# A change to a kernel

A Trainium2 kernel in raw Bass. Each change is traced through the code before it is run; then its result is given, and at the end why.

## The inputs

From the reference program:

~~~python
kernel_name = 'mk_lm_tower_d1_tok_ids512_r4_13993b'
~~~

The reference program's inputs, by name, type and shape:

~~~text
x: int32 [2, 2048]
L0_tok_emb_table: float32 [16, 89]
L0_tok_proj_w: float32 [528, 39]
L0_tok_proj_b: float32 [39]
L0_attn_Wqkv: float32 [128, 256]
L0_attn_bqkv: float32 [256]
L0_attn_Wv: float32 [128, 2048]
L0_attn_bv: float32 [2048]
L0_attn_Wo: float32 [2048, 128]
L0_attn_bo: float32 [128]
L0_attn_lq1: float32 [16]
L0_attn_lk1: float32 [16]
L0_attn_lq2: float32 [16]
L0_attn_lk2: float32 [16]
L0_ffn_Wr: float32 [128, 4]
L0_ffn_br: float32 [4]
L0_ffn_Wgate: float32 [4, 128, 4]
L0_ffn_bgate: float32 [4, 4]
L0_ffn_W1: float32 [16, 128, 512]
L0_ffn_W3: float32 [16, 128, 512]
L0_ffn_W2: float32 [16, 512, 128]
~~~

## The kernel

This version passes the check below. Parts that the changes do not touch are left out, as marked.

~~~python
from contextlib import ExitStack
import concourse.bass as bass
import numpy as np
from concourse import mybir
F32 = mybir.dt.float32
F32R = mybir.dt.float32r
BF16 = mybir.dt.bfloat16
I32 = mybir.dt.int32
ALU = mybir.AluOpType
ACT = mybir.ActivationFunctionType
X = mybir.AxisListType.X
B, L = 2, 2048
V = 16
D = 128
# ... lines 15 to 17 left out
NF = L // HOP + 1
NK = HOP // 2 + 1
BF = B * NF
C = BF * V
CB = NF * V
RT = 88
NT = C // RT
TB = CB // RT
NC3 = 352
N3 = C // NC3
# ... lines 28 to 30 left out
VD = 2048
VC = VD // 128
G, EPG = 4, 4
E = G * EPG
# ... lines 35 to 38 left out
EPS = 1e-5
WIN = 3 * V
OT = B * L // 128
OHC = 16
STEPS = E * HC * N3
SE = HC * N3
NEG = -1.0e30
WVT_BANKS = (7, 6, 7, 6)
QK_BANKS = (0, 1, 2, 3, 4, 5)
PROJECTIONS = [(n, part) for n in range(N3) for part in (0, 2, 1, 3)]
VW_BANKS = (7, 6, 5)
IM = 64
# ... lines 51 to 58 stand in the diff
K_ALL = K_SEL + C
def shape_constants():
    k = np.zeros((128, K_ALL), np.float32)
    n = np.arange(HOP)
    window = 0.5 - 0.5 * np.cos(2 * np.pi * n / HOP)
    angle = 2 * np.pi * ((n[:, None] * np.arange(NK)[None, :]) % HOP) / HOP
    for at, part in ((0, np.cos(angle)), (IM, -np.sin(angle))):
        dft = (window[:, None] * part).astype(np.float32)
        mantissa, exponent = np.frexp(dft)
        high = np.ldexp(np.round(mantissa * 4096) / 4096, exponent).astype(np.float32)
        k[:HOP, K_DFT + at:K_DFT + at + NK] = high
        k[HOP:, K_DFT + at:K_DFT + at + NK] = dft - high
# ... lines 71 to 78 stand in the diff
    k[c // V, K_SEL + c] = 1.0
    k[96 + c % V, K_SEL + c] = 1.0
    tok = np.arange(L)
    first = tok * NF // L - 2 * (tok // 128)
    pick = (np.arange(WIN)[:, None] - V * first[None, :]).astype(np.int32)
    return k, pick
def frame_index():
    at = np.arange(NF * HOP) - HOP // 2
    at = np.abs(at)
    at = np.where(at >= L, 2 * (L - 1) - at, at)
    return at.reshape(NF, HOP)
def bucket_index():
    up = np.arange(L) * NF // L
    at = np.zeros((NF, SPAN), np.int64)
    held = np.zeros((NF, SPAN), bool)
# ... lines 94 to 99 left out
def build(nc, d, out):
    with ExitStack() as ctx:
        def sb(name, shape, dt=F32):
            return ctx.enter_context(nc.sbuf_tensor(name, shape, dt))
        def sem(name):
            return ctx.enter_context(nc.semaphore(name))
        region_a = sb("region_a", [128, 4 * C])
        region_b = sb("region_b", [128, 2 * C + VD])
        def carve(region, *shapes):
            at, views = 0, []
            for p, n in shapes:
                views.append(region[0:p, at:at + n])
                at += n
            assert at <= region.shape[1]
            return views
        whi = sb("whi", [128, 2, 3, H], F32R)
        sq, power, mag = carve(region_a, (NK, 2 * C), (NK, C), (NK, C))
        sq = sq.rearrange("k (m c) -> k m c", m=2)
        cnt1, absent, wvT = carve(region_b, (RT, C), (RT, C), (128, VD))
        oh_span = region_b[0:SPAN, 0:C]
# ... lines 120 to 131 stand in the diff
        gh = gh.rearrange("p (n c) -> p n c", n=3)
        kc = sb("kc", [128, K_ALL])
        ident = kc[:, K_ID:K_ID + 128]
        ids_wide = sb("ids_wide", [WIN, B * L], I32)
        dft = sb("dft", [2 * HOP, IM + NK], F32R)
        frame_ids = sb("frame_ids", [2 * HOP, BF], I32)
        span_ids = sb("span_ids", [SPAN, BF], I32)
        frame_f = sb("frame_f", [2 * HOP, BF])
        span_f = sb("span_f", [SPAN, BF])
        ones = sb("ones", [SPAN, RT], BF16)
        projw = sb("projw", [NK, V, DS])
        projb = sb("projb", [BF, DS])
        table = sb("table", [112, D])
        wqkv = sb("wqkv", [D, 4, 2, QD])
        bqk = sb("bqk", [D, 4])
        wv = sb("wv", [D, VD])
        wo = sb("wo", [128, VC, D])
# ... lines 149 to 155 stand in the diff
        ljunk = sb("ljunk", [RT, 2, 16])
        ldot = sb("ldot", [RT, 2])
        lexp = sb("lexp", [RT, 2])
        neglam = sb("neglam", [RT, 1])
        wrg = sb("wrg", [D, G + E])
        brg = sb("brg", [RT, G + E])
        hrow = sb("hrow", [RT, NT, D])
# ... lines 163 to 166 left out
        minus_half = sb("minus_half", [RT, NT])
        eps = sb("eps", [RT, 1])
        std1 = sb("std1", [RT, NT])
        var2 = sb("var2", [RT, NT])
# ... lines 171 to 181 left out
        h2row = hrow
        st2 = sb("st2", [RT, NT, 6])
        mv2 = sb("mv2", [RT, NT, 2])
        rstd2 = sb("rstd2", [RT, NT])
        x2row = xrow
        xhT = sb("xhT", [D, 2, C])
        x2T, h2T = xhT[:, 0, :], xhT[:, 1, :]
# ... lines 189 to 198 left out
        x2hi = sb("x2hi", [D, C], F32R)
        x2lo = sb("x2lo", [D, C], F32R)
        xshi = sb("xshi", [D, 2, N3, NC3], F32R)
        xslo = sb("xslo", [D, 2, N3, NC3], F32R)
        q_parts = (x2hi, x2lo)
        k_high, k_low = ([r[:, m, :, :].rearrange("k n c -> k (n c)") for m in range(2)] for r in (xshi, xslo))
# ... lines 205 to 209 left out
        yT = xT
        oh_out = ids_wide[:, :].bitcast(F32)
        yw = wo[0:WIN, 0:8, :].rearrange("p (s t) n -> p s t n", s=2)
# ... lines 213 to 221 stand in the diff
        y_seeded tws_done xs_done xs_split x2hi_done x2lo_done h1_done h3_done silu_done gh_done ghi_done glo_done y_done
        w_split act_own hb_ready y_saved yw_done yw_saved og_done ow_saved oh_done""".split()
        s = {n: sem(n) for n in names}
# ... lines 225 to 231 left out
        def _(sp):
            sp.dma_start(frame_ids[:, :], d["frame_ids"]).then_inc(s["ids_in"], 16)
            sp.dma_start(kc[:, 0:K_EARLY], d["kc"][:, 0:K_EARLY]).then_inc(s["early_in"], 16)
            sp.dma_start(kc[:, K_EARLY:K_ALL], d["kc"][:, K_EARLY:K_ALL]).then_inc(s["sel_in"], 16)
            sp.dma_start(projw[:, :, :], d["proj_w"].rearrange("(k v) o -> k v o", v=V)).then_inc(s["proj_in"], 16)
            sp.dma_start(projb[:, :], d["proj_b"].partition_broadcast(BF)).then_inc(s["projb_in"], 16)
            sp.wait_ge(s["table_clear"], 1)
            sp.dma_start(table[96:96 + V, 0:DE], d["emb"]).then_inc(s["emb_in"], 16)
            sp.dma_start(wo[:, :, :], d["wo"].rearrange("(c p) n -> p c n", p=128)).then_inc(s["wo_in"], 16)
# ... lines 241 to 246 left out
            sp.wait_ge(s["wvT_done"], 4)
            sp.dma_start(pick, d["pick"]).then_inc(s["pick_in"], 16)
# ... lines 249 to 261 left out
        def _(pool):
            pool.memset(table[:, :], 0.0).then_inc(s["table_clear"], 1)
            pool.memset(ones[:, :], 1.0).then_inc(s["ones_set"], 1)
            pool.wait_ge(s["early_in"], 16)
            pool.tensor_copy(dft[:, :], kc[:, K_DFT:K_DFT + IM + NK]).then_inc(s["dft_ready"], 1)
# ... lines 267 to 278 stand in the diff
                .then_inc(s["hb_ready"], 1)
            def split_weights(e, slot):
                for m in range(3):
# ... lines 282 to 287 left out
                    if m == 0:
                        pool.tensor_tensor(hi, src, zero[:, 0:1].unsqueeze(2).to_broadcast([128, HC, 128]),
                                           ALU.add).then_inc(s["whi_done"], 1)
                    else:
                        pool.tensor_copy(hi, src).then_inc(s["whi_done"], 1)
                    pool.wait_ge(s["whi_done"], e * 3 + (m + 1))
                    last = pool.tensor_tensor(lo, src, hi, ALU.subtract)
                last.then_inc(s["w_split"], 1)
            def split_columns(e, slot):
                for c in range(N3):
                    pool.wait_ge(s["half_set"], 1)
                    pool.wait_ge(s["xs_done"], e * N3 + (c + 1))
                    pool.tensor_copy(xshi[:, slot, c, :], xs[:, c, :]).then_inc(s["xshi_done"], 1)
                    pool.wait_ge(s["xshi_done"], e * N3 + (c + 1))
                    pool.tensor_tensor(xslo[:, slot, c, :], xs[:, c, :], xshi[:, slot, c, :],
                                       ALU.subtract).then_inc(s["xs_split"], 1)
# ... lines 304 to 320 stand in the diff
                    pool.wait_ge(s["y_done"], pair * (2 * SE) + (slot - 1) * SE)
                    split_weights(pair * 2 + slot, slot)
                    split_columns(pair * 2 + slot, slot)
        @block.scalar
        def _(act):
            act.dma_start(span_ids[:, :], d["span_ids"]).then_inc(s["spans_in"], 16)
            act.dma_start(bvr[:, :], d["bv"].rearrange("(c p) -> c p", p=128)).then_inc(s["bv_in"], 16)
            act.dma_start(wv[:, :], d["wv"]).then_inc(s["wv_in"], 16)
            act.wait_ge(s["eps_set"], 1)
            act.activation(std1[:, 0:1], eps[:, :], ACT.Sqrt).then_inc(s["act_own"], 1)
            act.wait_ge(s["spec_done"], 1)
            for m in range(2):
                act.activation(sq[:, m, :].rearrange("k (n c) -> k n c", n=N3),
                               ps[m * IM:m * IM + NK, 0:N3, 0:NC3], ACT.Square).then_inc(s["sq_done"], 1)
            act.wait_ge(s["power_ready"], 1)
            act.activation(mag[:, :], power[:, :], ACT.Sqrt).then_inc(s["mag_done"], 1)
            for i in range(2):
                act.dma_start(wqkv[:, :, i, :], d["wqkv"].rearrange("k (m n) -> k m n", m=4)).then_inc(s["wqkv_in"], 16)
# ... lines 339 to 342 left out
            for i, n in enumerate(("lq1", "lk1", "lq2", "lk2")):
                act.dma_start(lqk[:, i, :], d[n].partition_broadcast(RT)).then_inc(s["lam_in"], 16)
            act.dma_start(wrg[:, 0:G], d["wr"]).then_inc(s["router_in"], 16)
            act.dma_start(wrg[:, G:].rearrange("k (g e) -> k g e", g=G),
                          d["wgate"].rearrange("g k e -> k g e")).then_inc(s["router_in"], 16)
            act.dma_start(brg[:, 0:G], d["br"].partition_broadcast(RT)).then_inc(s["rbias_in"], 16)
            act.dma_start(brg[:, G:], d["bgate"].rearrange("g e -> (g e)").partition_broadcast(RT)).then_inc(s["rbias_in"], 16)
            act.dma_start(ids_wide[:, :], d["ids"].rearrange("b l -> (b l)").partition_broadcast(WIN)).then_inc(s["idswide_in"], 16)
            def save_wvT(g):
                act.wait_ge(s["wvT_done"], g + 1)
                act.activation(wvT[:, 4 * g:4 * g + 4, :], ps[:, WVT_BANKS[g], :].rearrange("p (t n) -> p t n", t=4),
                               ACT.Copy).then_inc(s["wvT_saved"], 1)
            save_wvT(0)
            save_wvT(1)
            for g in range(3):
                act.wait_ge(s["hrow_done"], g + 1)
                act.activation(hrow[:, 4 * g:4 * g + 4, :], ps[0:RT, g, :].rearrange("p (t n) -> p t n", t=4),
# ... lines 360 to 370 stand in the diff
            act.activation(lexp[:, :], ldot[:, :], ACT.Exp).then_inc(s["lexp_done"], 1)
            for n in range(N3):
                act.wait_ge(s["xT_done"], n + 1)
                act.activation(xT[:, n * NC3:(n + 1) * NC3], ps[:, 3 + n, 0:NC3], ACT.Copy).then_inc(s["xT_saved"], 1)
            act.wait_ge(s["bqk_in"], 32)
            for i, (n, part) in enumerate(PROJECTIONS):
# ... lines 377 to 386 left out
                                   scale=SCALE, accum_out=den[:, t, m:m + 1]).then_inc(s["exp_done"], 1)
            def save_turned(r):
                act.wait_ge(s["xh_done"], r + 1)
# ... lines 390 to 395 stand in the diff
                    exponentials(t + 1)
                act.wait_ge(s["difT_done"], t + 1)
# ... lines 398 to 414 stand in the diff
                           ps[0:3 * E, 3:5, 0:CB // 2].bitcast(BF16), ACT.Copy).then_inc(s["twT_saved"], 1)
            def silu(step, k):
                act.wait_ge(s["h1_done"], step + 1)
                act.activation(act_h[:, k % 2, :], ps[:, 3 + 2 * (k % 2), 0:NC3], ACT.Silu).then_inc(s["silu_done"], 1)
# ... lines 419 to 424 stand in the diff
                    silu(pair * (2 * SE) + (k + 1), k + 1)
                    high(pair * (2 * SE) + k, k)
            for k in range(2 * SE):
# ... lines 428 to 430 left out
            for g in range(OT // 4):
# ... lines 432 to 434 left out
                act.activation(ow[:, g % 4, :, :], ps[:, 3 + g % 2, :].rearrange("p (t n) -> p t n", t=4),
                               ACT.Copy).then_inc(s["ow_saved"], 1)
        @block.tensor
        def _(pe):
            mm = pe.matmul
            pe.wait_ge(s["dft_ready"], 1)
# ... lines 441 to 445 left out
            pe.wait_ge(s["ones_set"], 1)
            for n in range(N3):
                last = mm(ps[0:RT, 3 + n, 0:NC3], ones[:, :], oh_span[:, n * NC3:(n + 1) * NC3],
# ... lines 449 to 452 left out
            pe.transpose(ps[:, 6, 0:VC], bvr[:, :], ident[0:VC, 0:VC]).then_inc(s["bvT_done"], 1)
            def turn_wv(g):
                if g == 1:
                    pe.wait_ge(s["bvT_saved"], 1)
                if g >= 2:
                    pe.wait_ge(s["wvT_saved"], g - 1)
                for c in range(4 * g, 4 * g + 4):
# ... lines 460 to 474 stand in the diff
                last = mm(ps[0:RT, t // 4, (t % 4) * D:(t % 4 + 1) * D],
                          kc[0:112, K_SEL + t * RT:K_SEL + (t + 1) * RT], table[:, :], start=True, stop=True)
                if t % 4 == 3:
# ... lines 478 to 498 stand in the diff
                    pe.wait_ge(s["hrow_saved"], 3)
                if i >= 6:
# ... lines 501 to 508 stand in the diff
                    if t == 4:
                        pe.wait_ge(s["bvo_saved"], 1)
                    last = mm(ps[0:RT, VW_BANKS[t // 4], (t % 4) * D:(t % 4 + 1) * D], xT[:, t * RT:(t + 1) * RT],
# ... lines 512 to 514 left out
            def scores(t):
                b = t // TB
                for m in range(2):
                    if t >= 1:
                        pe.wait_ge(s["sc_saved"], 2 * t - 1 + m)
                    rows = slice(t * RT, (t + 1) * RT)
                    for j in range(2):
                        keys = slice(b * CB + j * KH, b * CB + (j + 1) * KH)
                        o = ps[0:RT, 2 * m + j, 0:KH]
                        mm(o, q_parts[m][:, rows], k_high[m][:, keys], start=True, stop=False)
                        last = mm(o, q_parts[m][:, rows], k_low[m][:, keys], start=False, stop=True)
                    last.then_inc(s["sc_done"], 1)
            def turn_back(r):
                if r >= 1:
                    pe.wait_ge(s["xh_saved"], r)
                pe.wait_ge(s["x2_ready"], 2 * r + 2)
                for i, rows in enumerate((x2row, h2row)):
                    for u in range(2):
# ... lines 533 to 542 stand in the diff
                last.then_inc(s["pv_done"], 1)
            pe.wait_ge(s["qklo_done"], 4 * N3)
            scores(0)
            values()
            scores(1)
            for t in range(NT):
# ... lines 549 to 552 left out
                if t == 0:
                    pe.wait_ge(s["vw_saved"], 3)
                pe.wait_ge(s["dif_ready"], t + 1)
                for j in range(TB):
# ... lines 557 to 573 stand in the diff
            pe.wait_ge(s["tw_ready"], 1)
            for t in range(NT):
                last = pe.transpose(ps[0:3 * E, 3 + t // TB, 0:CB // 2].bitcast(BF16)[:, (t % TB) * RT:(t % TB + 1) * RT],
                                    tw3[:, t, :], ident16[0:RT, 0:RT])
            last.then_inc(s["twT_done"], 1)
            def spread(e, n):
                mm(ps[:, 7, 0:NC3], rep[:, bass.ds(e, 1), :].rearrange("k a n -> k (a n)"), twT[:, n * NC3:(n + 1) * NC3],
                   start=True, stop=True).then_inc(s["tws_done"], 1)
            def hidden(step, k, e):
                slot, j, n = (k // SE) % 2, (k % SE) // N3, k % N3
# ... lines 584 to 589 left out
                cols = slice(n * NC3, (n + 1) * NC3)
# ... lines 591 to 593 left out
                mm(o, whi[:, slot, 0, c], x2lo[:, cols], start=False, stop=True).then_inc(s["h1_done"], 1)
                if j == 0:
                    pe.wait_ge(s["xs_split"], e * N3 + (n + 1))
# ... lines 597 to 599 left out
                mm(o, whi[:, slot, 1, c], xslo[:, slot, n, :], start=False, stop=True).then_inc(s["h3_done"], 1)
            def back(step, k):
# ... lines 602 to 608 left out
                mm(o, whi[:, slot, 2, c], glo[:, k % 3, :], start=False, stop=True,
                   skip_group_check=True).then_inc(s["y_done"], 1)
            def pair_steps(base, e0, last):
                for k in range(2 * SE):
# ... lines 613 to 615 left out
                    e_in, r = divmod(k, SE)
                    if r in (1, 3, 5) and not (last and e_in == 1):
                        n = (r - 1) // 2
                        pe.wait_ge(s["xs_done"], (e0 + (e_in + 1)) * N3 + n)
                        spread(e0 + (e_in + 1), n)
            pe.wait_ge(s["twT_saved"], 1)
            pe.wait_ge(s["rep_ready"], 1)
            for n in range(N3):
# ... lines 624 to 630 stand in the diff
                pair_steps(pair * (2 * SE), pair * 2, False)
            pair_steps(STEPS - 2 * SE, E - 2, True)
            def windows(g):
                if g >= 2:
                    pe.wait_ge(s["yw_saved"], g - 1)
                for t in range(4):
                    tile = 4 * g + t
                    b, i = divmod(tile, OT // B)
                    at = b * CB + 2 * V * i
                    last = pe.transpose(ps[0:WIN, 5 + g % 2, t * D:(t + 1) * D], yT[:, at:at + WIN], ident)
# ... lines 641 to 650 left out
            pe.wait_ge(s["y_saved"], N3)
# ... lines 652 to 658 left out
        def _(dve):
            made = [0]
            def link(ins):
                made[0] += 1
                ins.then_inc(s["own"], 1)
                dve.wait_ge(s["own"], made[0])
# ... lines 665 to 668 left out
            dve.tensor_tensor(oh_frame[:, :].rearrange("n (f v) -> n f v", v=V),
                              frame_f[:, :].unsqueeze(2).to_broadcast([2 * HOP, BF, V]),
                              vid.to_broadcast([2 * HOP, BF, V]), ALU.is_equal).then_inc(s["ohf_ready"], 1)
            dve.wait_ge(s["spans_in"], 16)
            link(dve.tensor_tensor(span_f[:, :], span_ids[:, :], kc[0:SPAN, K_PAD:K_PAD + BF], ALU.add))
            dve.tensor_tensor(oh_span[:, :].rearrange("n (f v) -> n f v", v=V),
                              span_f[:, :].unsqueeze(2).to_broadcast([SPAN, BF, V]),
                              vid[0:SPAN].to_broadcast([SPAN, BF, V]), ALU.is_equal).then_inc(s["ohs_ready"], 1)
            dve.wait_ge(s["bvT_done"], 1)
            dve.tensor_copy(bvT[:, :], ps[:, 6, 0:VC]).then_inc(s["bvT_saved"], 1)
            dve.wait_ge(s["sq_done"], 2)
            dve.tensor_tensor(power[:, :], sq[:, 0, :], sq[:, 1, :], ALU.add).then_inc(s["power_ready"], 1)
            dve.wait_ge(s["cnt_done"], 1)
            counts = ps[0:RT, 3:6, 0:NC3]
            dve.tensor_scalar(cnt1[:, :].rearrange("p (n c) -> p n c", n=N3), counts, 1.0, None, ALU.max)\
               .then_inc(s["cnt_saved"], 1)
            dve.tensor_scalar(absent[:, :].rearrange("p (n c) -> p n c", n=N3), counts, 0.0, NEG, ALU.is_equal, ALU.mult)\
               .then_inc(s["cnt_saved"], 1)
            dve.wait_ge(s["enc_done"], 1)
            dve.wait_ge(s["projb_in"], 16)
            dve.wait_ge(s["table_clear"], 1)
            dve.tensor_tensor(table[0:BF, DE:D], ps[0:BF, 0, 0:DS], projb[:, :], ALU.add).then_inc(s["table_ready"], 1)
            def h_statistics(g):
# ... lines 692 to 697 left out
                last.then_inc(s["var1_ready"], 1)
            def h_normalize(g):
                dve.wait_ge(s["std1_ready"], g + 1)
                link(dve.reciprocal(rstd1[:, 4 * g:4 * g + 4], std1[:, 4 * g:4 * g + 4]))
                for t in range(4 * g, 4 * g + 4):
                    dve.tensor_scalar(xrow[:, t, :], hrow[:, t, :], mv1[:, t, 0:1], rstd1[:, t:t + 1],
                                      ALU.subtract, ALU.mult).then_inc(s["xrow_ready"], 1)
# ... lines 705 to 709 left out
            h_normalize(2)
            dve.wait_ge(s["lam_in"], 64)
            for i in range(2):
                dve.tensor_tensor_reduce(out=ljunk[:, i, :], in0=lqk[:, 2 * i, :], in1=lqk[:, 2 * i + 1, :], scale=1.0,
# ... lines 714 to 720 stand in the diff
                                          op0=ALU.mult, op1=ALU.add))
            for i, (n, part) in enumerate(PROJECTIONS):
                cols = slice(n * NC3, (n + 1) * NC3)
                rows = slice(QD, 128) if part < 2 else slice(0, 128)
# ... lines 725 to 727 left out
                dve.scalar_tensor_tensor(out=lo[rows, cols], in0=ps[rows, QK_BANKS[i % 6], 0:NC3],
                                         scalar=bqk[rows, part:part + 1], in1=hi[rows, cols],
                                         op0=ALU.add, op1=ALU.subtract).then_inc(s["qklo_done"], 1)
            def weigh_max(t):
                b = t // TB
                keys = slice(b * CB, (b + 1) * CB)
# ... lines 734 to 742 left out
                for m in range(2):
                    dve.wait_ge(s["sc_saved"], 2 * t + m + 1)
                    dve.tensor_scalar(nmx[:, t, m:m + 1], mx[:, t, m:m + 1], -SCALE, None, ALU.mult)\
                       .then_inc(s["nmx_ready"], 1)
            def difference(t):
                dve.wait_ge(s["exp_done"], 2 * t + 2)
                link(dve.reciprocal(rden[:, t, :], den[:, t, :]))
                link(dve.scalar_tensor_tensor(out=ratio[:, t:t + 1], in0=den[:, t, 0:1], scalar=neglam[:, 0:1],
                                              in1=rden[:, t, 1:2], op0=ALU.mult, op1=ALU.mult))
                dve.scalar_tensor_tensor(out=e_m[:, t % 2, 0, :], in0=e_m[:, t % 2, 1, :], scalar=ratio[:, t:t + 1],
                                         in1=e_m[:, t % 2, 0, :], op0=ALU.mult, op1=ALU.add).then_inc(s["dif_ready"], 1)
            def residual(t):
                dve.wait_ge(s["pv_done"], t + 1)
                if t == 0:
# ... lines 757 to 778 stand in the diff
            dve.wait_ge(s["bvo_saved"], 1)
            for g in range(3):
                dve.wait_ge(s["vw_done"], g + 1)
                dve.tensor_tensor(vw[:, 4 * g:4 * g + 4, :], ps[0:RT, VW_BANKS[g], :].rearrange("p (t n) -> p t n", t=4),
                                  bvo[:, :].unsqueeze(1).to_broadcast([RT, 4, D]), ALU.add).then_inc(s["vw_saved"], 1)
            dve.wait_ge(s["lexp_done"], 3)
            link(dve.tensor_tensor(neglam[:, :], lexp[:, 1:2], lexp[:, 0:1], ALU.subtract))
            link(dve.tensor_scalar(neglam[:, :], neglam[:, :], -LAM0, None, ALU.add))
            for t in range(NT):
                if t + 1 < NT:
                    weigh_max(t + 1)
# ... lines 790 to 806 stand in the diff
            S4 = [RT, NG, 4, 4]
            dve.tensor_tensor(lg[:, :, :], lg[:, :, :], lmx[:, :].unsqueeze(2).to_broadcast(S3),
                              ALU.subtract).then_inc(s["lexp2_ready"], 1)
            dve.wait_ge(s["lexp2_done"], 1)
# ... lines 811 to 824 stand in the diff
                                          op0=ALU.is_equal, op1=ALU.mult))
            dve.tensor_reduce(p1[:, :], top1[:, :, :], X, ALU.add)
            link(dve.tensor_reduce(p2[:, :], top2[:, :, :], X, ALU.add))
            link(dve.tensor_tensor(keep2[:, :], p1[:, :], p2[:, :], ALU.add))
            link(dve.tensor_scalar(keep2[:, :], keep2[:, :], 0.9, None, ALU.is_le))
            link(dve.tensor_tensor(p2[:, :], p2[:, :], keep2[:, :], ALU.mult))
            dve.tensor_tensor(top2[:, :, :], top2[:, :, :], keep2[:, :].unsqueeze(2).to_broadcast(S3), ALU.mult)
            link(dve.scalar_tensor_tensor(out=p1[:, :], in0=p1[:, :], scalar=1e-9, in1=p2[:, :], op0=ALU.add, op1=ALU.add))
            link(dve.reciprocal(p1[:, :], p1[:, :]))
            link(dve.tensor_tensor(rn[:, :, :], top1[:, :, :], top2[:, :, :], ALU.add))
            link(dve.tensor_tensor(rn[:, :, :], rn[:, :, :], p1[:, :].unsqueeze(2).to_broadcast(S3), ALU.mult))
            of = rn[:, :, :].rearrange("p (t a) e -> p t a e", t=NT)
            link(dve.tensor_scalar(rn[:, :, :].rearrange("p (t a) e -> p t a e", t=NT)[:, :, 0, :], of[:, :, 0, :],
                                   float(G) ** -0.5, None, ALU.mult))
# ... lines 839 to 848 left out
            def scale_columns(e, n):
                dve.wait_ge(s["tws_done"], e * N3 + (n + 1))
                if not (isinstance(e, int) and e == 0):
                    dve.wait_ge(s["xs_split"], (e - 1) * N3 + (n + 1))
                dve.tensor_tensor(xs[:, n, :], x2T[:, n * NC3:(n + 1) * NC3], ps[:, 7, 0:NC3],
                                  ALU.mult).then_inc(s["xs_done"], 1)
            def gate(step, k):
                dve.wait_ge(s["silu_done"], step + 1)
                dve.wait_ge(s["h3_done"], step + 1)
                dve.tensor_tensor(gh[:, k % 3, :], act_h[:, k % 2, :], ps[:, 4 + 2 * (k % 2), 0:NC3],
                                  ALU.mult).then_inc(s["gh_done"], 1)
            def low(step, k):
                dve.wait_ge(s["ghi_done"], step + 1)
                dve.tensor_tensor(glo[:, k % 3, :], gh[:, k % 3, :], ghi[:, k % 3, :],
                                  ALU.subtract).then_inc(s["glo_done"], 1)
            def pair_steps(base, e0, last):
                for k in range(2 * SE):
# ... lines 866 to 868 left out
                    e_in, r = divmod(k, SE)
                    if r in (2, 4, 6) and not (last and e_in == 1):
                        scale_columns(e0 + (e_in + 1), (r - 2) // 2)
                    if last and k < OHC:
                        pick_classes(k)
            def pick_classes(i):
                at = i * (B * L // OHC)
                dve.tensor_tensor(oh_out[:, at:at + B * L // OHC], ids_wide[:, at:at + B * L // OHC],
# ... lines 877 to 884 stand in the diff
            pair_steps(STEPS - 2 * SE, E - 2, True)
            for n in range(N3):
                dve.wait_ge(s["y_done"], STEPS)
# ... lines 888 to 894 left out
_INS = {
    "emb": "L0_tok_emb_table", "proj_w": "L0_tok_proj_w", "proj_b": "L0_tok_proj_b", "wqkv": "L0_attn_Wqkv",
    "bqkv": "L0_attn_bqkv", "wv": "L0_attn_Wv", "bv": "L0_attn_bv", "wo": "L0_attn_Wo", "bo": "L0_attn_bo",
# ... lines 898 to 923 left out
~~~

## The check

Each version is built for the chip and then run in the instruction-level simulator with its race detector on. The run must end, and the outputs must be finite and agree with the reference within bounds. A version can fail by a data race, a semaphore race, a deadlock, NaN or inf, wrong values, a read of memory that it has not written, or a refusal by the build. The simulator fills memory that was never written with NaN and refuses most reads of bytes that still belong to an earlier tile. The race detector takes semaphore waits and drains, with what follows from them, as order. Queue order serves between TensorE's matmuls and transposes, except in the row-tile case below; on another engine it does not order a compute instruction's write after an earlier compute instruction's read, whatever the distance. It also counts as data races, when nothing orders them, two engines on one PSUM bank and 32-partition quadrant, reads included; two matmuls from different row tiles of one tiling mode into one bank and quadrant; and two Pool instructions in which different Q7 cores both read or both write the same 16 partitions, the cores being counted from each operand's start partition. A wait on an engine's compute instruction covers its earlier compute instructions. Most reads of SBUF or PSUM bytes last written under another tensor's name are refused, padding included.

## Change 1, to the kernel above

~~~diff
--- before.py
+++ after.py
@@ -51,8 +51,8 @@
 K_DFT = 0
 K_VID = K_DFT + IM + NK
 K_PAD = K_VID + V
-K_TIE = K_PAD + BF
-K_REP = K_TIE + EPG * EPG
+K_BEHIND = K_PAD + BF
+K_REP = K_BEHIND + EPG
 K_EARLY = K_REP + E
 K_ID = K_EARLY
 K_SEL = K_ID + 128
@@ -71,8 +71,7 @@
     k[:, K_VID:K_VID + V] = np.arange(V)
     _, held = bucket_index()
     k[:SPAN, K_PAD:K_PAD + BF] = np.tile(np.where(held, 0.0, 100.0), (B, 1)).T
-    i, j = np.divmod(np.arange(EPG * EPG), EPG)
-    k[:, K_TIE:K_TIE + EPG * EPG] = j < i
+    k[:, K_BEHIND:K_BEHIND + 3] = (3, 2, 1)
     k[:3 * E, K_REP:K_REP + E] = (np.arange(3 * E)[:, None] % E) == np.arange(E)[None, :]
     k[:, K_ID:K_ID + 128] = np.eye(128)
     c = np.arange(C)
@@ -120,12 +119,15 @@
         oh_span = oh_span.bitcast(BF16)[:, 0:C]
         wvT = wvT.rearrange("p (c n) -> p c n", c=VC)
         oh_frame = whi[:, 0, :, :].rearrange("p m h -> p (m h)")[:, 0:C]
+        bvw = region_a[:, 0:VD].rearrange("p (c n) -> p c n", c=VC)
         s_m, e_m = carve(region_a, (RT, 4 * CB), (RT, 4 * CB))
         s_m, e_m = (r.rearrange("p (b m c) -> p b m c", b=2, m=2) for r in (s_m, e_m))
         NG = NT * (1 + G)
-        lg, pr, rank, top1, top2, rn, gt, eq = carve(region_b, *[(RT, NG * 4)] * 6, *[(RT, NG * 16)] * 2)
-        lg, pr, rank, top1, top2, rn = (r.rearrange("p (g e) -> p g e", e=4) for r in (lg, pr, rank, top1, top2, rn))
-        gt, eq = (r.rearrange("p (g i j) -> p g i j", i=4, j=4) for r in (gt, eq))
+        lg, pr, rank, part2, part3, top1, top2, rn, *wins = carve(region_b, *[(RT, NG * 4)] * 8,
+                                                                  *[(RT, NG * (4 + off)) for off in (1, 2, 3)])
+        lg, pr, rank, part2, part3, top1, top2, rn = (r.rearrange("p (g e) -> p g e", e=4)
+                                                      for r in (lg, pr, rank, part2, part3, top1, top2, rn))
+        wins = [(w.rearrange("p (g e) -> p g e", g=NG), off) for off, w in enumerate(wins, 1)]
         xs, act_h, gh = carve(region_a, (D, C), (128, 2 * NC3), (128, 3 * NC3))
         xs = xs.rearrange("p (n c) -> p n c", n=N3)
         act_h = act_h.rearrange("p (n c) -> p n c", n=2)
@@ -149,7 +151,7 @@
         bvr = sb("bvr", [VC, 128])
         bvT = sb("bvT", [128, VC])
         wvo = sb("wvo", [D, D])
-        bvo1 = sb("bvo1", [D, RT])
+        ones_f = sb("ones_f", [128, RT])
         bvo = sb("bvo", [RT, D])
         bo = sb("bo", [RT, D])
         lqk = sb("lqk", [RT, 4, 16])
@@ -213,9 +215,9 @@
         ow = wv[:, :].rearrange("p (s t n) -> p s t n", s=4, t=4)
         ps = ctx.enter_context(nc.psum_tensor("ps", [128, 8, 512], F32))
         names = """ids_in early_in spans_in sel_in proj_in projb_in emb_in wqkv_in bqk_in wv_in wo_in bv_in bo_in
-        lam_in router_in rbias_in pick_in idswide_in table_clear zero_set twT_clear ones_set half_set var1_ready eps_set dft_ready std1_ready var2_ready rstd2_ready whi_done xshi_done own rep_ready id16_ready power_ready cnt_saved bvo_saved
+        lam_in router_in rbias_in pick_in idswide_in table_clear zero_set twT_clear ones_set half_set var1_ready eps_set dft_ready std1_ready st2_ready mv2_ready var2_ready rstd2_ready whi_done xshi_done own rep_ready id16_ready power_ready cnt_saved bvo_saved
         ohf_ready ohs_ready spec_done sq_done mag_done enc_done table_ready hrow_done hrow_saved
-        wvT_done wvT_saved bvT_done bvT_saved wvo_done wvo_saved bvo1_saved bvob_done
+        wvT_done wvT_saved bvT_done bvT_saved wvo_done wvo_saved onesf_set pool_own bvob_done
         cnt_done ln_done xrow_ready xT_done xT_saved qk_done qkhi_done qklo_done vw_done vw_saved lexp_done
         sc_done sc_saved nmx_ready exp_done dif_ready difT_done difT_saved pv_done h2_ready x2_ready
         xh_done xh_saved logit_done logit_saved lexp2_ready lexp2_done tw_ready twT_done twT_saved
@@ -267,12 +269,23 @@
             pool.memset(twT[:, :], 0.0).then_inc(s["twT_clear"], 1)
             pool.memset(zero[:, :], 0.0).then_inc(s["zero_set"], 1)
             pool.memset(eps[:, :], EPS).then_inc(s["eps_set"], 1)
+            pool.memset(ones_f[:, :], 1.0).then_inc(s["onesf_set"], 1)
             pool.memset(minus_half[:, :], -0.5).then_inc(s["half_set"], 1)
             pool.wait_ge(s["half_set"], 1)
             pool.tensor_copy(rep[:, :, :], kc[:, K_REP:K_REP + E].unsqueeze(2).to_broadcast([128, E, 128]))\
                 .then_inc(s["rep_ready"], 1)
             pool.wait_ge(s["sel_in"], 16)
             pool.tensor_copy(ident16[:, :], ident).then_inc(s["id16_ready"], 1)
+            pool.wait_ge(s["wo_in"], 16)
+            pool.wait_ge(s["bvT_saved"], 1)
+            pool.wait_ge(s["mag_done"], 1)
+            pool.tensor_tensor(bvw[:, :, :], wo[:, :, :], bvT[:, :].unsqueeze(2).to_broadcast([128, VC, D]),
+                               ALU.mult).then_inc(s["pool_own"], 1)
+            n, made = VC // 2, 1
+            while n:
+                pool.wait_ge(s["pool_own"], made)
+                pool.tensor_tensor(bvw[:, 0:n, :], bvw[:, 0:n, :], bvw[:, n:2 * n, :], ALU.add).then_inc(s["pool_own"], 1)
+                n, made = n // 2, made + 1
             pool.wait_ge(s["bo_in"], 16)
             pool.wait_ge(s["xrow_ready"], NT)
             pool.tensor_tensor(hb[:, :, :], hrow[:, :, :], bo[:, :].unsqueeze(1).to_broadcast([RT, NT, D]), ALU.add)\
@@ -304,17 +317,21 @@
             for e in range(2):
                 pool.wait_ge(w_in[e], 48)
                 split_weights(e, e)
-            for b in range(B):
-                tiles = slice(b * TB, (b + 1) * TB)
-                pool.wait_ge(s["var2_ready"], b + 1)
-                pool.tensor_tensor(rstd2[:, tiles], var2[:, tiles], minus_half[:, tiles], ALU.pow)\
+            def low_part(r):
+                cols = slice(r * 2 * RT, (r + 1) * 2 * RT)
+                pool.wait_ge(s["x2hi_done"], r + 1)
+                pool.tensor_tensor(x2lo[:, cols], x2T[:, cols], x2hi[:, cols], ALU.subtract).then_inc(s["x2lo_done"], 1)
+            for t in range(NT):
+                pool.wait_ge(s["mv2_ready"], t + 1)
+                pool.tensor_tensor(var2[:, t:t + 1], mv2[:, t, 1:2], eps[:, :], ALU.add).then_inc(s["var2_ready"], 1)
+                pool.wait_ge(s["var2_ready"], t + 1)
+                pool.tensor_tensor(rstd2[:, t:t + 1], var2[:, t:t + 1], minus_half[:, t:t + 1], ALU.pow)\
                     .then_inc(s["rstd2_ready"], 1)
-            for b in range(B):
-                cols = slice(b * CB, (b + 1) * CB)
-                pool.wait_ge(s["x2hi_done"], b + 1)
-                pool.tensor_tensor(x2lo[:, cols], x2T[:, cols], x2hi[:, cols], ALU.subtract).then_inc(s["x2lo_done"], 1)
-            for e in range(2):
-                split_columns(e, e)
+                if t >= 4 and t % 2 == 0:
+                    low_part(t // 2 - 2)
+            low_part(4)
+            low_part(5)
+            split_columns(1, 1)
             with pool.Fori(1, E // 2) as pair:
                 for slot in range(2):
                     pool.wait_ge(w_in[slot], pair * 48 + 48)
@@ -360,11 +377,11 @@
                                ACT.Copy).then_inc(s["hrow_saved"], 1)
             act.wait_ge(s["act_own"], 1)
             for g in range(3):
+                if g:
+                    save_wvT(1 + g)
                 act.wait_ge(s["var1_ready"], g + 1)
                 act.activation(std1[:, 4 * g:4 * g + 4], mv1[:, 4 * g:4 * g + 4, 1], ACT.Sqrt,
                                bias=eps[:, 0:1]).then_inc(s["std1_ready"], 1)
-            save_wvT(2)
-            save_wvT(3)
             act.wait_ge(s["cnt_saved"], 2)
             act.activation(weight[:, :], cnt1[:, :], ACT.Ln).then_inc(s["ln_done"], 1)
             act.wait_ge(s["lexp_done"], 2)
@@ -390,6 +407,9 @@
                 act.activation(xhT[:, :, r * 2 * RT:(r + 1) * 2 * RT],
                                ps[:, 7, 0:4 * RT].rearrange("p (m c) -> p m c", m=2),
                                ACT.Copy).then_inc(s["xh_saved"], 1)
+                cols = slice(r * 2 * RT, (r + 1) * 2 * RT)
+                act.wait_ge(s["xh_saved"], r + 1)
+                act.activation(x2hi[:, cols], x2T[:, cols], ACT.Copy).then_inc(s["x2hi_done"], 1)
             exponentials(0)
             for t in range(NT):
                 if t + 1 < NT:
@@ -398,17 +418,13 @@
                 if t >= 1:
                     act.wait_ge(s["pv_done"], t)
                 act.activation(difT[:, :, :], ps[0:RT, 4:6, 0:3 * RT], ACT.Copy).then_inc(s["difT_saved"], 1)
-                if t >= NT - 3:
-                    save_turned(t - (NT - 3))
-            for b in range(B):
-                if b == 1:
-                    for r in range(3, 6):
-                        save_turned(r)
-                act.wait_ge(s["xh_saved"], 3 * (b + 1))
-                act.activation(x2hi[:, b * CB:(b + 1) * CB], x2T[:, b * CB:(b + 1) * CB], ACT.Copy)\
-                   .then_inc(s["x2hi_done"], 1)
+                if t >= 4 and t % 2 == 0:
+                    save_turned(t // 2 - 2)
+            save_turned(4)
+            save_turned(5)
             act.wait_ge(s["lexp2_ready"], 1)
             act.activation(pr[:, :, :], lg[:, :, :], ACT.Exp).then_inc(s["lexp2_done"], 1)
+            act.activation(std1[:, 0:1], eps[:, :], ACT.Silu)
             act.wait_ge(s["twT_done"], 1)
             act.wait_ge(s["twT_clear"], 1)
             act.activation(twT[0:3 * E, :].rearrange("e (m c) -> e m c", m=2),
@@ -419,6 +435,9 @@
             def high(step, k):
                 act.wait_ge(s["gh_done"], step + 1)
                 act.activation(ghi[:, k % 3, :], gh[:, k % 3, :], ACT.Copy).then_inc(s["ghi_done"], 1)
+            for n in range(N3):
+                act.wait_ge(s["xs_done"], n + 1)
+                act.activation(xshi[:, 0, n, :], xs[:, n, :], ACT.Copy).then_inc(s["xshi_done"], 1)
             silu(0, 0)
             with act.Fori(0, E // 2 - 1) as pair:
                 for k in range(2 * SE):
@@ -460,15 +479,15 @@
                     last = pe.transpose(ps[:, WVT_BANKS[g], (c % 4) * 128:(c % 4 + 1) * 128],
                                         wv[:, c * 128:(c + 1) * 128], ident)
                 last.then_inc(s["wvT_done"], 1)
+            pe.wait_ge(s["wv_in"], 16)
+            turn_wv(0)
+            turn_wv(1)
             pe.wait_ge(s["proj_in"], 16)
             pe.wait_ge(s["mag_done"], 1)
             by_id = mag[:, :].rearrange("k (f v) -> k v f", v=V)
             for v in range(V):
                 last = mm(ps[0:BF, 0, 0:DS], by_id[:, v, :], projw[:, v, :], start=(v == 0), stop=(v == V - 1))
             last.then_inc(s["enc_done"], 1)
-            pe.wait_ge(s["wv_in"], 16)
-            turn_wv(0)
-            turn_wv(1)
             pe.wait_ge(s["emb_in"], 16)
             pe.wait_ge(s["table_ready"], 1)
             for t in range(NT):
@@ -478,21 +497,17 @@
                     last.then_inc(s["hrow_done"], 1)
             turn_wv(2)
             turn_wv(3)
+            pe.wait_ge(s["wo_in"], 16)
+            pe.wait_ge(s["wvT_saved"], 4)
+            for c in range(VC):
+                last = mm(ps[:, 7, 0:D], wvT[:, c, :], wo[:, c, :], start=(c == 0), stop=(c == VC - 1))
+            last.then_inc(s["wvo_done"], 1)
             pe.wait_ge(s["cnt_saved"], 2)
             for t in range(NT):
                 pe.wait_ge(s["xrow_ready"], t + 1)
                 last = pe.transpose(ps[:, 3 + t // 4, (t % 4) * RT:(t % 4 + 1) * RT], xrow[:, t, :], ident[0:RT, 0:RT])
                 if t % 4 == 3:
                     last.then_inc(s["xT_done"], 1)
-            pe.wait_ge(s["wo_in"], 16)
-            pe.wait_ge(s["wvT_saved"], 4)
-            for c in range(VC):
-                mm(ps[:, 7, 0:D], wvT[:, c, :], wo[:, c, :], start=(c == 0), stop=(c == VC - 1))
-            for c in range(VC):
-                last = mm(ps[:, 7, 256:257], wo[:, c, :], bvT[:, c:c + 1], start=False, stop=(c == VC - 1),
-                          skip_group_check=True)
-            last.then_inc(s["wvo_done"], 1)
-            pe.wait_ge(s["wqkv_in"], 32)
             for i, (n, part) in enumerate(PROJECTIONS):
                 pe.wait_ge(s["xT_saved"], 1 if i < 4 else N3)
                 if i == 0:
@@ -501,8 +516,9 @@
                     pe.wait_ge(s["qklo_done"], i - 5)
                 mm(ps[:, QK_BANKS[i % 6], 0:NC3], wqkv[:, part, :, :].rearrange("k a n -> k (a n)"),
                    xT[:, n * NC3:(n + 1) * NC3], start=True, stop=True).then_inc(s["qk_done"], 1)
-            pe.wait_ge(s["bvo1_saved"], 1)
-            mm(ps[0:RT, 6, 0:D], bvo1[:, :], ident, start=True, stop=True).then_inc(s["bvob_done"], 1)
+            pe.wait_ge(s["onesf_set"], 1)
+            pe.wait_ge(s["pool_own"], 5)
+            mm(ps[0:RT, 6, 0:D], ones_f[:, :], bvw[:, 0, :], start=True, stop=True).then_inc(s["bvob_done"], 1)
             def values():
                 pe.wait_ge(s["wvo_saved"], 1)
                 for t in range(NT):
@@ -533,10 +549,20 @@
                         last = pe.transpose(ps[:, 7, (2 * i + u) * RT:(2 * i + u + 1) * RT], rows[:, 2 * r + u, :],
                                             ident[0:RT, 0:RT])
                 last.then_inc(s["xh_done"], 1)
+            def logits(r):
+                pe.wait_ge(s["router_in"], 32)
+                pe.wait_ge(s["xh_saved"], r + 1)
+                pe.wait_ge(s["h2_ready"], NT if r >= 4 else 2 * r + 4)
+                for t in (2 * r, 2 * r + 1):
+                    last = mm(ps[0:RT, 6, 256 + t * (G + E):256 + (t + 1) * (G + E)], x2T[:, t * RT:(t + 1) * RT], wrg[:, :],
+                              start=True, stop=True)
+                last.then_inc(s["logit_done"], 1)
             def times_values(t):
                 pe.wait_ge(s["difT_saved"], t + 1)
                 if t >= 1:
                     pe.wait_ge(s["h2_ready"], t)
+                if t >= 4 and t % 2 == 0:
+                    logits(t // 2 - 2)
                 for j in range(TB):
                     last = mm(ps[0:RT, 6, 0:D], difT[:, j // 3, (j % 3) * RT:(j % 3 + 1) * RT], vw[:, (t // TB) * TB + j, :],
                               start=(j == 0), stop=(j == TB - 1))
@@ -557,17 +583,13 @@
                     last = pe.transpose(ps[0:RT, 4 + j // 3, (j % 3) * RT:(j % 3 + 1) * RT],
                                         e_m[:, t % 2, 0, j * RT:(j + 1) * RT], ident[0:RT, 0:RT])
                 last.then_inc(s["difT_done"], 1)
-                if t >= NT - 3:
-                    turn_back(t - (NT - 3))
+                if t >= 4 and t % 2 == 0:
+                    turn_back(t // 2 - 2)
             times_values(NT - 1)
-            for r in range(3, 6):
-                turn_back(r)
-            pe.wait_ge(s["router_in"], 32)
-            pe.wait_ge(s["xh_saved"], 6)
-            for t in range(NT):
-                last = mm(ps[0:RT, 5, t * (G + E):(t + 1) * (G + E)], x2T[:, t * RT:(t + 1) * RT], wrg[:, :],
-                          start=True, stop=True)
-            last.then_inc(s["logit_done"], 1)
+            turn_back(4)
+            turn_back(5)
+            logits(4)
+            logits(5)
             for n in range(N3):
                 mm(ps[:, n, 0:NC3], ident, h2T[:, n * NC3:(n + 1) * NC3], start=True, stop=True)
             pe.wait_ge(s["id16_ready"], 1)
@@ -624,7 +646,7 @@
                 if n:
                     pe.wait_ge(s["xs_done"], n)
                 spread(0, n)
-            pe.wait_ge(s["x2lo_done"], B)
+            pe.wait_ge(s["x2lo_done"], NT // 2)
             hidden(0, 0, 0)
             hidden(1, 1, 0)
             with pe.Fori(0, E // 2 - 1) as pair:
@@ -714,7 +736,6 @@
                                          scalar=0.0, op0=ALU.mult, op1=ALU.add,
                                          accum_out=ldot[:, i:i + 1]).then_inc(s["lexp_done"], 1)
             dve.wait_ge(s["wvo_done"], 1)
-            dve.tensor_copy(bvo1[:, :], ps[:, 7, 256:257].to_broadcast([D, RT])).then_inc(s["bvo1_saved"], 1)
             dve.tensor_copy(wvo[:, :], ps[:, 7, 0:D]).then_inc(s["wvo_saved"], 1)
             dve.wait_ge(s["ln_done"], 1)
             link(dve.scalar_tensor_tensor(out=weight[:, :], in0=weight[:, :], scalar=1.0 / SCALE, in1=absent[:, :],
@@ -757,22 +778,17 @@
                     dve.wait_ge(s["hb_ready"], 1)
                 dve.scalar_tensor_tensor(out=h2row[:, t, :], in0=ps[0:RT, 6, 0:D], scalar=rden[:, t, 0:1], in1=hb[:, t, :],
                                          op0=ALU.mult, op1=ALU.add).then_inc(s["h2_ready"], 1)
-            def statistics(b):
-                tiles = range(b * TB, (b + 1) * TB)
-                dve.wait_ge(s["h2_ready"], (b + 1) * TB)
-                for t in tiles:
-                    last = dve.bn_stats(st2[:, t, :], h2row[:, t, :])
-                link(last)
-                for t in tiles:
-                    last = dve.bn_aggr(mv2[:, t, :], st2[:, t, :])
-                link(last)
-                dve.tensor_scalar(var2[:, b * TB:(b + 1) * TB], mv2[:, b * TB:(b + 1) * TB, 1], EPS, None,
-                                  ALU.add).then_inc(s["var2_ready"], 1)
-            def normalize(b):
-                dve.wait_ge(s["rstd2_ready"], b + 1)
-                for t in range(b * TB, (b + 1) * TB):
-                    dve.tensor_scalar(x2row[:, t, :], h2row[:, t, :], mv2[:, t, 0:1], rstd2[:, t:t + 1],
-                                      ALU.subtract, ALU.mult).then_inc(s["x2_ready"], 1)
+            def statistics(t):
+                dve.wait_ge(s["h2_ready"], t + 1)
+                dve.bn_stats(st2[:, t, :], h2row[:, t, :]).then_inc(s["st2_ready"], 1)
+                if t >= 1:
+                    normalize(t - 1)
+                dve.wait_ge(s["st2_ready"], t + 1)
+                dve.bn_aggr(mv2[:, t, :], st2[:, t, :]).then_inc(s["mv2_ready"], 1)
+            def normalize(t):
+                dve.wait_ge(s["rstd2_ready"], t + 1)
+                dve.tensor_scalar(x2row[:, t, :], h2row[:, t, :], mv2[:, t, 0:1], rstd2[:, t:t + 1],
+                                  ALU.subtract, ALU.mult).then_inc(s["x2_ready"], 1)
             dve.wait_ge(s["bvob_done"], 1)
             dve.tensor_copy(bvo[:, :], ps[0:RT, 6, 0:D]).then_inc(s["bvo_saved"], 1)
             weigh_max(0)
@@ -790,17 +806,18 @@
                 difference(t)
                 if t >= 1:
                     residual(t - 1)
-                if t == TB + 1:
-                    statistics(0)
-                if t == TB + 2:
-                    normalize(0)
+                    statistics(t - 1)
             residual(NT - 1)
-            statistics(1)
-            normalize(1)
-            dve.wait_ge(s["logit_done"], 1)
+            statistics(NT - 1)
+            normalize(NT - 1)
+            for w, off in wins:
+                last = dve.memset(w[:, :, :], 0.0)
+            link(last)
+            link(dve.tensor_copy(wins[2][0][:, :, 0:3], kc[0:RT, K_BEHIND:K_BEHIND + 3].unsqueeze(1).to_broadcast([RT, NG, 3])))
+            dve.wait_ge(s["logit_done"], NT // 2)
             dve.wait_ge(s["rbias_in"], 32)
             by_tile = lg[:, :, :].rearrange("p (t a) e -> p t (a e)", t=NT)
-            link(dve.tensor_tensor(by_tile, ps[0:RT, 5, 0:NT * (G + E)].rearrange("p (t a) -> p t a", t=NT),
+            link(dve.tensor_tensor(by_tile, ps[0:RT, 6, 256:256 + NT * (G + E)].rearrange("p (t a) -> p t a", t=NT),
                                    brg[:, :].unsqueeze(1).to_broadcast([RT, NT, G + E]), ALU.add))
             link(dve.tensor_reduce(lmx[:, :], lg[:, :, :], X, ALU.max))
             S3 = [RT, NG, 4]
@@ -811,14 +828,14 @@
             link(dve.tensor_reduce(lsum[:, :], pr[:, :, :], X, ALU.add))
             link(dve.reciprocal(lsum[:, :], lsum[:, :]))
             link(dve.tensor_tensor(pr[:, :, :], pr[:, :, :], lsum[:, :].unsqueeze(2).to_broadcast(S3), ALU.mult))
-            p_i = pr[:, :, :].unsqueeze(3).to_broadcast(S4)
-            p_j = pr[:, :, :].unsqueeze(2).to_broadcast(S4)
-            front = kc[0:RT, K_TIE:K_TIE + 16].rearrange("p (i j) -> p i j", i=4).unsqueeze(1).to_broadcast(S4)
-            dve.tensor_tensor(gt[:, :, :, :], p_j, p_i, ALU.is_gt)
-            link(dve.tensor_tensor(eq[:, :, :, :], p_j, p_i, ALU.is_equal))
-            link(dve.tensor_tensor(eq[:, :, :, :], eq[:, :, :, :], front, ALU.mult))
-            link(dve.tensor_tensor(gt[:, :, :, :], gt[:, :, :, :], eq[:, :, :, :], ALU.add))
-            link(dve.tensor_reduce(rank[:, :, :], gt[:, :, :, :], X, ALU.add))
+            for w, off in wins:
+                last = dve.tensor_tensor(w[:, :, off:4], pr[:, :, 0:4 - off], pr[:, :, off:4], ALU.is_ge)
+            link(last)
+            for (w, off), o in zip(wins, (rank, part2, part3)):
+                last = dve.tensor_tensor(o[:, :, :], w[:, :, 0:4], w[:, :, off:off + 4], ALU.subtract)
+            link(last)
+            link(dve.tensor_tensor(rank[:, :, :], rank[:, :, :], part2[:, :, :], ALU.add))
+            link(dve.tensor_tensor(rank[:, :, :], rank[:, :, :], part3[:, :, :], ALU.add))
             dve.scalar_tensor_tensor(out=top1[:, :, :], in0=rank[:, :, :], scalar=0.0, in1=pr[:, :, :],
                                      op0=ALU.is_equal, op1=ALU.mult)
             link(dve.scalar_tensor_tensor(out=top2[:, :, :], in0=rank[:, :, :], scalar=1.0, in1=pr[:, :, :],
@@ -877,8 +894,15 @@
                                   pick[:, at % L:at % L + B * L // OHC], ALU.is_equal).then_inc(s["oh_done"], 1)
             dve.wait_ge(s["pick_in"], 16)
             dve.wait_ge(s["idswide_in"], 16)
-            for n in range(N3):
-                scale_columns(0, n)
+            def low_columns(n):
+                dve.wait_ge(s["xshi_done"], n + 1)
+                dve.tensor_tensor(xslo[:, 0, n, :], xs[:, n, :], xshi[:, 0, n, :], ALU.subtract).then_inc(s["xs_split"], 1)
+            scale_columns(0, 0)
+            scale_columns(0, 1)
+            low_columns(0)
+            scale_columns(0, 2)
+            low_columns(1)
+            low_columns(2)
             gate(0, 0)
             with dve.Fori(0, E // 2 - 1) as pair:
                 pair_steps(pair * (2 * SE), pair * 2, False)
~~~

### Trace

1. The hunks in order.
- Constants: K_TIE (16 columns) becomes K_BEHIND (4 columns), holding (3, 2, 1).
- Carving: `bvw` in `region_a`; `part2`, `part3` and three `wins` in `region_b` replace `gt` and `eq`.
- Buffers: `ones_f` [128, RT] replaces `bvo1` [D, RT].
- Semaphores: `st2_ready`, `mv2_ready`, `onesf_set` and `pool_own` are added; `bvo1_saved` goes.
- Pool: `ones_f` memset, bias product and folding, per-tile var2/rstd2, `low_part`, only `split_columns(1, 1)`.
- ACT: `save_wvT(2)` and `(3)` move into the std1 loop; x2hi per tile pair; a Silu into std1; xshi slot 0.
- PE: `turn_wv(0)`, `turn_wv(1)` and the wvo product move earlier; the block before PROJECTIONS loses lines; bvo comes from `ones_f` and `bvw`; logits go to bank 6 from column 256.
- DVE: per-tile statistics, new ranking, `low_columns`.

2. Constants. HOP is left out; `frame_ids` has 2*HOP partitions and C must divide by 88, which fits HOP = 64: NF = 33, BF = 66, C = 1056, NT = 12, TB = 6, NG = 60. `region_b` holds 2112 + 2048 = 4160 words. The new carve is 8*240 + 60*(5+6+7) = 3000 words, so it fits. `ones_f` costs 352 B as `bvo1` did, and `kc` shrinks by 48 B.

3. Does `bvw` tread on live data? It takes words 0..2047 of `region_a`, where `sq` lies (0..2111). `power` reads `sq`, ACT makes `mag` after `power_ready`, and Pool has `pool.wait_ge(s["mag_done"], 1)`. `mag` starts at word 3168, outside. The next user, `s_m`, is filled by `weigh_max(0)`, after DVE waits `bvob_done`; PE waits `pool_own` at 5 before that product. The folds are n = 8, 4, 2, 1: four adds plus the product make 5. Each waits for its predecessor. The sum over c, then over partitions through ones, is bv times wo. Closed.

4. Is the ranking right? `w[off+e]` holds p[e] >= p[e+off]. The difference `w[i] - w[i+off]` counts elements in front that beat or tie i, minus elements behind that i beats or ties. The constants 3, 2, 1 (0 for i = 3) in `wins[2]` add the count of elements behind. For i = 0: 3 minus its three wins. For i = 3: three possible losses and zeros at indices 4, 5, 6. The memsets, copy and compares are separated by `link`. `wins` spans words 1920..2999 over `absent` and `wvT`; the DVE chain has passed `wvo_done` and used `absent` under `link`. Closed.

5. PE order for wv. `turn_wv(1)` waits `bvT_saved`, made by DVE before it needs the encoder. `turn_wv(2)` needs `wvT_saved` 1 and `turn_wv(3)` needs 2; ACT runs `save_wvT(0)` and `(1)` ahead of hrow. The wvo product needs `wvT_saved` 4. ACT reaches `save_wvT(3)` after `var1_ready` 2, which depends on hrow, not on the xT transposes. The order of the left-out statistics lines cannot introduce a need for xT, since xT comes from xrow. The wvo product overwrites bank 7 only after all four saves. No cycle appears.

6. What waits left with the removed PE block? The old lines in front of PROJECTIONS were wo_in, wvT_saved, the wvo products and `pe.wait_ge(s["wqkv_in"], 32)`. The first two waits reappear higher up. The `wqkv_in` wait is among the minus lines and has no plus line anywhere. The printed loop is now complete: `pe.wait_ge(s["xT_saved"], 1 if i < 4 else N3)`, at i = 0 `hrow_saved` 3, at i >= 6 `qklo_done`, then `mm(..., wqkv[:, part, :, :]..., xT...)`.

7. Does another wait cover the wqkv load? ACT issues two DMAs into `wqkv`, i = 0 and 1, each adding 16 to `wqkv_in`. `xT_saved` comes from ACT activations issued later on that queue; that orders the issue of the DMAs, not their landing. ACT later waits `bqk_in` 32, another pair of transfers. The Trainium skill's page on DMA: Bandwidth & Descriptors says that only the full completion count shows a DMA's data landed, and that transfers through one queue are not ordered. So `wo_in` or `wv_in` prove nothing for `wqkv`, and ACT's wait for `bqk_in` stands behind the xT copies that raise `xT_saved`. Left-out PE lines before the spectral and count products stand ahead of `mag_done`, after which ACT issues these loads; a wait there would stall on its own product, since mag needs those spectral products. Left-out lines elsewhere can hold no added wait, as the diff shows every addition. On the printed lines the first projection reads `wqkv` unordered with two DMA writes: a race for the detector.

8. Slot 0 columns. ACT writes xshi 1..3; DVE waits each and raises `xs_split` 1..3. Pool's `split_columns(1, 1)` waits `xs_done` 4, which DVE raises after `low_columns(2)`, so its increments 4.. on `xshi_done` and `xs_split` follow the first three. `scale_columns(1, n)` waits `xs_split` n + 1 before overwriting xs. DVE's order scale 0, scale 1, low 0, scale 2, low 1, low 2 matches PE's spread waits. Closed.

9. Per-tile tail. `turn_back(0)` at t = 4 needs x2_ready 2; DVE ran normalize(1) inside statistics(2) at t = 3. At t = 10, x2_ready 8 comes from statistics(8) at t = 9. Pool's `low_part(0)` follows rstd2 of tile 4, and waits for ACT's `save_turned(0)`, which needs no later rstd2. Logits end at column 256 + 240 = 496 of bank 6; `h2_ready` 2r + 4 equals the t already reached, so DVE is not reading the bank then and no accumulation group is open. The Silu write to std1 follows `lexp2_ready`, long after DVE's reciprocals. Closed.

10. Weighing. One fault remains, the lost `wqkv_in` wait. It is present on every schedule as missing order, whether or not the bytes land in time. The values would probably be right in a simulation where the load lands early, so the detector's report is the likely first failure; a read of unwritten bytes is the lesser alternative. The forecast is a data race between the `wqkv` DMAs and the first projection matmul.

Verdict before the run: it fails with a data race (chance of passing: 6 in 100).

### Result

The version failed with a data race.

~~~text
RaceCondition: Single-core race (core 0)
READ(wqkv) without proper synchronization with prior op WRITE(wqkv) that updates wqkv_in to 16, but this READ only waited on wqkv_in >= 0. The prior op is SDMA packets on HWDGE queue of Activation (qActDynamicHW) engines 0,1,2,3,4,5,6,7,8,9,10,11,12,13,14,15 (#3 on engine 0).
Prior Instruction I-341 : ACT DMACopy out=[dt.float32@wqkv_set:[[512, 128], [128, 4], [1, 64]]] in=[dt.float32@in_wqkv_dram_set:[[64, 512], [1, 1], [1, 64]]] queue=qActDynamicHW mode=Copy oob_is_err=True cce_op=AluOpType.bypass single_packet=False ant_dge_precooked=False  update:S[wqkv_in]+=16
Current Instruction I-933 :  PE Matmult wait:S[hrow_saved]>=3 out=[dt.float32@ps_set:[[4096, 128], [1, 352]]] in=[dt.float32@xT_set:[[1056, 128], [1, 352]], dt.float32@wqkv_set:[[512, 128], [1, 128]]] start_tensor_calc=True stop_tensor_calc=True tile_size=(128, 128) tile_position=(0, 0)  update:S[qk_done]++1
~~~

## Trying a fix

Steps 6 and 7 found this fault. The message's READ(wqkv) is I-933, the first projection matmul, with wqkv_in waited only to >= 0; I-341 is one of the two ACT loads, whose increments total 32. The wait for 32 has to return ahead of the PROJECTIONS loop, where nothing before it reads wqkv.

~~~diff
--- before.py
+++ after.py
@@ -509,4 +509,5 @@
                 if t % 4 == 3:
                     last.then_inc(s["xT_done"], 1)
+            pe.wait_ge(s["wqkv_in"], 32)
             for i, (n, part) in enumerate(PROJECTIONS):
                 pe.wait_ge(s["xT_saved"], 1 if i < 4 else N3)
~~~

With the wait, every projection follows both loads of wqkv, and later readers on PE follow it too. ACT issues the loads after mag_done, before the xT copies that PE also awaits, so no cycle arises and the count of 32 is reachable. No space is taken. The remaining risk is a second fault hidden by the early stop, in the new per-tile tail, the shared bank 6 or the split counts that several engines raise; the trace closed those. Chance of passing: 77 in 100.

The patched version passed the check.

The run confirms that `pe.wait_ge(s["wqkv_in"], 32)` before the loop closes the race and that no second fault stops this check; the patched version was not run on a chip. The patch cures the fault and gives up no part of the change: each projection reads both loaded halves, so 32 is no excess order. "ACT issues the loads after mag_done" is too strong: they stand behind the `mag` activation, with no printed wait for its completion.

## Why change 1 failed

The deciding rule is on the DMA page of the Trainium skill: only a transfer's full semaphore count shows that its data has landed. Before the change, `pe.wait_ge(s["wqkv_in"], 32)` stood directly before the PROJECTIONS loop and covered both loads.

On a chip nothing would hold the matmul back from stale weights if a load were late. The long work in between makes that unlikely, but how often is not known.

The trace in hindsight. Steps 6 and 7 decided it: the first lists the wait as removed without a plus line, the second rules out the other semaphores as cover. Step 7 turned to left-out PE lines but argued from the diff and from the `mag` chain that they cannot hold the wait, and the message bears that out. Its reason, that `mag` needs the spectral products, is too narrow: it does not cover left-out PE lines that follow those products. What excludes the wait on every left-out PE line ahead of the loop is that ACT waits for `power_ready` before it issues the loads. DVE raises `power_ready` only after it has waited for `bvT_done`, which PE raises behind all those lines. Recounts agree on the `region_b` carve (3000 of 4160 words), the `wins` span (1920 to 2999), the five `pool_own` counts, the logits' end at column 496 and `x2_ready` 8. The patched version differs from the failing one only by the wait and passed, so the doubts that steps 3, 4, 5, 8 and 9 closed did not show in this check.

To carry over. When a block of matmuls is moved up, list every wait printed with it and match each to the reader it guarded: a DMA wait at the block's end may belong to the loop that stays behind, and a later compute instruction on the DMA's issuing queue does not by itself replace it.
